# A change to a kernel

A Trainium2 kernel in raw Bass. Each change is traced through the code before it is run; then its result is given, and at the end why.

## The inputs

From the reference program:

~~~python
kernel_name = 'mk_metaformer_d4_conv_nchw256_r2_1d916c'
~~~

The reference program's inputs, by name, type and shape:

~~~text
x: float32 [8, 128, 32, 32]
L0_conv_w_off: float32 [27, 128, 3, 3]
L0_conv_b_off: float32 [27]
L0_conv_w_conv: float32 [128, 1152]
L0_ffn_gate_w: float32 [128, 8]
L0_ffn_gate_b: float32 [8]
L0_ffn_W1: float32 [8, 128, 256]
L0_ffn_b1: float32 [8, 256]
L0_ffn_W2: float32 [8, 256, 128]
L0_ffn_b2: float32 [8, 128]
L1_conv_weight: float32 [128, 128, 3, 3]
L1_conv_bias: float32 [128]
L1_ffn_W_gat: float32 [128, 16]
L1_ffn_att_src: float32 [4, 4]
L1_ffn_att_dst: float32 [4, 4]
L1_ffn_b_gat: float32 [16]
L1_ffn_ln_gamma: float32 [16]
L1_ffn_ln_beta: float32 [16]
L1_ffn_W1: float32 [4, 128, 256]
L1_ffn_b1: float32 [4, 256]
L1_ffn_W2: float32 [4, 256, 128]
L1_ffn_b2: float32 [4, 128]
L1_ffn_edge_index: int32 [2, 524288]
L2_conv_W_in: float32 [128, 512]
L2_conv_conv_w: float32 [256, 1, 4]
L2_conv_conv_b: float32 [256]
L2_conv_W_x: float32 [256, 40]
L2_conv_W_dt: float32 [8, 256]
L2_conv_b_dt: float32 [256]
L2_conv_A_log: float32 [256, 16]
L2_conv_D: float32 [256]
L2_conv_W_out: float32 [256, 128]
L2_ffn_router_w: float32 [8, 128]
L2_ffn_w1: float32 [8, 128, 128]
L2_ffn_b1: float32 [8, 128]
L2_ffn_w2: float32 [8, 128, 128]
L2_ffn_b2: float32 [8, 128]
L3_conv_W: float32 [128, 128, 3, 3]
L3_ffn_gate_w: float32 [128, 8]
L3_ffn_gate_b: float32 [8]
L3_ffn_w1: float32 [8, 128, 512]
L3_ffn_b1: float32 [8, 512]
L3_ffn_w2: float32 [8, 512, 128]
L3_ffn_b2: float32 [8, 128]
~~~

## The kernel

This version passes the check below. Parts that the changes do not touch are left out, as marked.

~~~python
from contextlib import ExitStack
import numpy as np
import concourse.bass as bass
from concourse import mybir
FP32 = mybir.dt.float32
I32 = mybir.dt.int32
U32 = mybir.dt.uint32
BF16 = mybir.dt.bfloat16
ALU = mybir.AluOpType
ACT = mybir.ActivationFunctionType
AX = mybir.AxisListType
P = 128
IMAGES, SIDE = 8, 32
POS = SIDE * SIDE
TOKENS = IMAGES * POS
BLK = 512
BLOCKS = TOKENS // BLK
TILES = TOKENS // P
PADDED = SIDE + 2
TAPS = 9
HUGE = 1.0e30
class Link:
    def __init__(self, eng, sem, base=0, apart=False):
        self.eng, self.sem, self.base, self.n, self.apart = eng, sem, base, 0, apart
    def __call__(self, ins):
        self.n += 1
        ins.then_inc(self.sem, 1)
        self.eng.wait_ge(self.sem, self.base + self.n)
        if self.apart:
            self.eng.nop(nofuse=True)
class Core:
    def __init__(self, nc, a, ctx):
        self.nc, self.a, self.ctx, self.sems = nc, a, ctx, []
# ... lines 34 to 41 stand in the diff
    def sem(self, name):
        self.sems.append(self.nc.alloc_semaphore(name=name))
        return self.sems[-1]
    def release(self):
        self.nc.clear_and_free_semaphores(self.sems)
        self.nc.all_engine_barrier()
        self.sems = []
    def image(self, b):
        return self.pad[:, :].rearrange("p (b y x) -> p b y x", b=IMAGES, y=PADDED)[:, b, :, :]
def start(K):
    nc, a = K.nc, K.a
    x_in, const = K.sem("x_in"), K.sem("constants_in")
    with nc.Block() as block:
        @block.sync
        def _(sp):
            for b in range(IMAGES):
                sp.dma_start(K.x[:, b * POS:(b + 1) * POS], a["x"][b].rearrange("c y x -> c (y x)")).then_inc(x_in, 16)
            sp.dma_start(K.ident[:, :], a["identity"]).then_inc(const, 16)
            sp.wait_ge(x_in, 16 * IMAGES)
            sp.wait_ge(const, 16)
# ... lines 62 to 68 stand in the diff
    with nc.Block() as block:
        @block.sync
        def _(sp):
            for b in range(IMAGES):
                sp.dma_start(a["out"][b].rearrange("c y x -> c (y x)"), K.x[:, b * POS:(b + 1) * POS]).then_inc(stored, 16)
            sp.wait_ge(stored, 16 * IMAGES)
# ... lines 75 to 148 stand in the diff
        rhs = K.image(i)[:, 16 * h + ky:16 * h + ky + 16, kx:kx + SIDE]
        last = pe.matmul(out, weights[:, t, :], rhs, start=(t == 0), stop=(t == TAPS - 1))
    return last
def conv_residual(K, tag, weight, bias=None):
    nc = K.nc
    loaded, w_ready, conv_done, added = K.sem(tag + "_w_loaded"), K.sem(tag + "_w_ready"), K.sem(tag + "_conv_done"), K.sem(tag + "_added")
    chain = K.sem(tag + "_chain")
    extreme, reduced = K.sem(tag + "_extreme"), K.sem(tag + "_reduced")
    with ExitStack() as ctx:
# ... lines 158 to 160 left out
        acc = K.bank[0:2]
        with nc.Block() as block:
            @block.sync
            def _(sp):
                sp.dma_start(w[:, :, :], weight).then_inc(loaded, 16)
                if bias is not None:
                    sp.dma_start(bt[:, :], bias).then_inc(loaded, 16)
            @block.gpsimd
            def _(pool):
                if bias is not None:
                    pool.wait_ge(extreme, 1)
                    pool.partition_all_reduce(s[:, 2:4], s[:, 0:2], P, bass.bass_isa.ReduceOp.max).then_inc(reduced, 1)
            @block.tensor
            def _(pe):
                pe.wait_ge(w_ready, 1)
                with pe.Fori(0, IMAGES) as i:
                    for h in range(2):
                        pe.wait_ge(added, i * 2 + h + 1)
                        conv_taps(pe, K, i, h, acc[h][:, :], w).then_inc(conv_done, 1)
            @block.vector
            def _(dve):
# ... lines 182 to 185 left out
                else:
                    link = Link(dve, chain)
                    flat = w[:, :, :].rearrange("p t o -> p (t o)")
# ... lines 189 to 203 left out
                    dve.tensor_scalar(flat, flat, s[:, 5:6], s[:, 4:5], ALU.subtract, ALU.mult).then_inc(w_ready, 1)
                dve.sem_inc(added, 2)
                with dve.Fori(0, IMAGES) as i:
                    for h in range(2):
                        dve.wait_ge(conv_done, i * 2 + h + 1)
                        blk = K.x[:, bass.ds(i * POS + h * BLK, BLK)]
                        dve.scalar_tensor_tensor(blk, acc[h][:, :], bt[:, 0:1], blk, ALU.add, ALU.add).then_inc(added, 1)
DY_ROWS, DX_ROWS, MASK_ROWS, OFF_ROWS = 0, TAPS, 2 * TAPS, 3 * TAPS
CHUNKS = POS // P
ANCHORS = SIDE + 1
CORNERS = 4
def deformable(K, tag):
    nc, a = K.nc, K.a
    sem = lambda name: K.sem(f"{tag}_{name}")
    SLOTS = 4
# ... lines 219 to 234 stand in the diff
        neg_qy, neg_qx, b_off = sb("neg_qy", [P, CHUNKS]), sb("neg_qx", [P, 1]), sb("b_off", [P, OFF_ROWS])
        base, zero = sb("base", [P, CHUNKS, OFF_ROWS]), sb("zero", [ANCHORS, P])
        img, flat = sb("img", [P, POS]), sb("flat", [OFF_ROWS, POS])
        tok = sb("tok", [P, CHUNKS, P])
        rows = [sb(f"rows{r}", [P, TAPS, CORNERS, P]) for r in range(SLOTS)]
        sums = [sb(f"sums{j}", [P, TAPS, P]) for j in range(2)]
        zt = [sb(f"zt{j}", [P, TAPS, GROUP * P]) for j in range(2)]
        off = sb("off", [P, CHUNKS, OFF_ROWS])
        mask = sb("mask", [P, CHUNKS, TAPS])
        clip, near, over, dist = [sb(n, [P, CHUNKS, 2 * TAPS]) for n in ("clip", "near", "over", "dist")]
        whole = sb("whole", [P, CHUNKS, 2 * TAPS], I32)
# ... lines 246 to 267 stand in the diff
                        sp.dma_start(grid[1 - dy:1 - dy + SIDE, dx * SIDE, c, :], zero[0:SIDE, :]).then_inc(table_in[b % 2], 16)
# ... lines 269 to 277 stand in the diff
                for n in range(N):
                    b, k, r = n // CHUNKS, n % CHUNKS, n % SLOTS
                    if k == 0:
# ... lines 281 to 287 stand in the diff
                                                in_offset=bass.IndirectOffsetOnAxis(ap=idx[b % 2][:, k * TAPS + t:k * TAPS + t + 1], axis=0)).then_inc(rows_in[r], 16)
            @block.tensor
            def _(pe):
# ... lines 291 to 313 stand in the diff
                        pe.wait_ge(tok_out, b * HALF + q)
                    for j in range(2):
                        at = (2 * q + j) * P
# ... lines 317 to 342 stand in the diff
            @block.scalar
            def _(act):
                act.preload_act_table_set("sigmoid_and_others")
                def tokens(b, q):
# ... lines 347 to 353 stand in the diff
                        act.wait_ge(table_in[(b - 1) % 2], ((b - 1) // 2 + 1) * IMAGE_STORES)
                    act.copy(tok[:, 2 * q:2 * q + 2, :].rearrange("p k c -> p (k c)"), tok_bank[:, 0:2 * P]).then_inc(tok_out, 1)
                def masks(b):
                    act.wait_ge(off_taken, b + 1)
# ... lines 358 to 390 stand in the diff
                def take_image(b):
                    if b:
# ... lines 393 to 399 stand in the diff
                link(dve.tensor_tensor(base[:, :, :], base[:, :, :], b_off[:, :].unsqueeze(1).broadcast_to([P, CHUNKS, OFF_ROWS]), ALU.add))
                def places(b):
# ... lines 402 to 408 stand in the diff
                    dve.wait_ge(off_taken, b + 1)
                    link(dve.tensor_scalar(clip[:, :, :], at, -2.0, float(SIDE + 1), ALU.max, ALU.min))
                    link(dve.tensor_copy(whole[:, :, :], clip[:, :, :]))
                    link(dve.tensor_copy(near[:, :, :], whole[:, :, :]))
                    link(dve.tensor_tensor(over[:, :, :], near[:, :, :], clip[:, :, :], ALU.is_gt))
# ... lines 414 to 416 left out
                    if b >= 2:
                        dve.wait_ge(rows_in[SLOTS - 1], (b - 1) * (CHUNKS // SLOTS) * GATHERS)
# ... lines 419 to 422 left out
                    link(dve.tensor_scalar(over[:, :, :], dist[:, :, :], -1.0, None, ALU.add))
                    dve.tensor_scalar(hat0[:, :, :], hat0[:, :, :], -1.0, 0.0, ALU.add, ALU.min)
                    link(dve.scalar_tensor_tensor(hat1[:, :, :], over[:, :, :], -1.0, over[:, :, :], ALU.mult, ALU.max))
                    link(dve.tensor_scalar(hat1[:, :, :], hat1[:, :, :], -1.0, 0.0, ALU.add, ALU.min))
                    dve.wait_ge(masked, b + 1)
# ... lines 428 to 437 stand in the diff
                    blk = K.x[:, h * GROUP * P:(h + 1) * GROUP * P]
                    dve.tensor_tensor(blk, blk, out_bank, ALU.add).then_inc(added, 1)
                places(0)
                take_image(1)
                for n in range(N):
                    b, k, r = n // CHUNKS, n % CHUNKS, n % SLOTS
# ... lines 444 to 456 stand in the diff
                            take_image(b + 2)
                    if n % GROUP == 1 and n > GROUP:
                        residual(n // GROUP - 1)
                residual(N // GROUP - 1)
# ... lines 461 to 467 left out
def moe(K, tag, E, F, kind, names):
# ... lines 469 to 473 left out
    loaded = s("loaded")
    R = 3 * E
    with ExitStack() as ctx:
        sb = lambda n, shape, dt=FP32: ctx.enter_context(nc.sbuf_tensor(f"{tag}_{n}", shape, dt))
# ... lines 478 to 483 left out
        with ExitStack() as inner:
# ... lines 485 to 493 left out
            logits, shifted, exped, chain = s("logits"), s("shifted"), s("exped"), s("chain")
            gated, turned, copied, idx_in = s("gated"), s("turned"), s("copied"), s("idx_in")
# ... lines 496 to 528 left out
                def _(act):
                    act.wait_ge(shifted, 1)
                    act.activation(p[:, :, :], tmp[:, :, :], ACT.Exp).then_inc(exped, 1)
                    n = 0
                    for _, dst in turns:
                        for g in range(BLOCKS):
                            act.wait_ge(turned, n + 1)
                            act.copy(dst[:, g * BLK:(g + 1) * BLK], K.bank[1 + n % 2][0:R, :]).then_inc(copied, 1)
                            n += 1
# ... lines 538 to 610 left out
        gate_spread, hid_ready, act_done, hid_gated, y_ready, added, ychain = (
# ... lines 612 to 615 left out
            def _(sp):
                sp.dma_start(w2[:, :, :], w2d.rearrange("e (c f) d -> f (e c) d", f=P)).then_inc(w2_in, 16)
# ... lines 618 to 641 left out
            def _(act):
                if kind != "first":
                    act.preload_act_table_set("gelu_and_others")
                act.wait_ge(wload, 16 * 5)
                with act.Fori(0, IMAGES) as i:
                    for h in range(2):
                        n = i * 2 + h
                        for k in range(STEPS):
                            act.wait_ge(hid_ready, n * STEPS + k + 1)
                            act.activation(hid[k % 3][:, :], h_bank[k % 3][:, :], ACT.Relu if kind == "first" else ACT.Gelu, bias=b1[:, k:k + 1]).then_inc(act_done, 1)
# ... lines 652 to 684 left out
D_INNER, D_STATE, D_CONV, DT_RANK = 256, 16, 4, 8
# ... lines 686 to 697 left out
def state_space(K, tag):
    nc, a = K.nc, K.a
    sem = lambda name: K.sem(f"{tag}_{name}")
# ... lines 701 to 705 left out
    loaded, const_ready, diag_ready, chain = sem("loaded"), sem("const_ready"), sem("diag_ready"), sem("chain_act")
    xm_made, conv_made, rows_made, dt_made, gate_made, out_made = [
        sem(n) for n in ("xm_made", "conv_made", "rows_made", "dt_made", "gate_made", "out_made")]
    xm_ready, raw_ready, xs_ready, rows_ready, logged, dt_ready = [
        sem(n) for n in ("xm_ready", "raw_ready", "xs_ready", "rows_ready", "logged", "dt_ready")]
# ... lines 711 to 713 left out
        sem(n) for n in ("rows_stored", "dtx_ready", "fed", "decay_ready", "scanned", "carried")]
    c_spread, weighted_dve, weighted_pool, summed_dve, summed_pool, y_out = [
        sem(n) for n in ("c_spread", "weighted_dve", "weighted_pool", "summed_dve", "summed_pool", "y_out")]
# ... lines 717 to 726 left out
    with ExitStack() as ctx:
        sb = lambda n, shape, dt=FP32: ctx.enter_context(nc.sbuf_tensor(f"{tag}_{n}", shape, dt))
# ... lines 729 to 745 left out
        y_bank, c_bank, bank = K.bank[4:6], K.bank[6], K.bank[7]
        both = lambda t: t[:, :].unsqueeze(1).broadcast_to([P, HALVES, BLK])
        piece = lambda c: slice(c * BLK, (c + 1) * BLK)
        grid = lambda t: t.rearrange("p (y x) -> p y x", x=SIDE)
        with nc.Block() as block:
            @block.sync
            def _(sp):
# ... lines 753 to 760 left out
                def image(i):
                    for d in range(DIRECTIONS):
                        g, j = i * DIRECTIONS + d, d % 2
                        sp.wait_ge(rows_stored, (g + 1) * 16)
                        for k in range(UNITS):
# ... lines 766 to 769 left out
                            if m >= 0 and m % D_STATE in POOL_STATES:
                                n = by_pool(0, m)
                                sp.wait_ge(weighted_pool, by_pool(g, m) + 1)
                                row = D_STATE + m % D_STATE
# ... lines 774 to 782 left out
            def _(pool):
# ... lines 784 to 803 left out
                def image(i, first=False):
# ... lines 805 to 843 left out
            def _(pe):
# ... lines 845 to 885 left out
                def image(i, first=False):
# ... lines 887 to 1148 left out
LANE = 128
CHUNK = P * LANE
EC = EDGES // CHUNK
# ... lines 1152 to 1154 left out
ROW = HEADS * (1 + EXPERTS1)
STATE = HEADS * (2 + EXPERTS1)
NODE_BITS, EDGE_BITS, LANE_BITS = 13, 19, 7
# ... lines 1158 to 1173 left out
    low = 1 << bit
# ... lines 1175 to 1183 left out
        last = dve.tensor_tensor(b[:, :, d, :, 1, :], x, z, ALU.min if d else ALU.max)
# ... lines 1185 to 1187 left out
    sem = lambda name: K.sem(f"{tag}_{name}")
    loaded, steps, turned, moved = sem("edges_loaded"), sem("steps"), sem("turned"), sem("moved")
# ... lines 1190 to 1198 left out
            def _(sp):
                for j in range(2):
                    sp.dma_start(raw[j][:, :], a["L1_ffn_edge_index"][j].rearrange("(p f) -> p f", p=P)).then_inc(loaded, 16)
                sp.dma_start(sign[:, :], a["sort_sign"]).then_inc(loaded, 16)
                sp.wait_ge(zeros_made, 1)
                for table in tables:
                    n, width = EDGES // P // ZERO_ROWS, ZERO_ROWS * table.shape[1]
                    sp.dma_start(table.rearrange("(p n e) f -> p n (e f)", p=P, n=n), zeros[:, 0:width].unsqueeze(1).broadcast_to([P, n, width])).then_inc(cleared, 16)
                sp.wait_ge(cleared, 16 * len(tables))
            @block.gpsimd
            def _(pool):
                pool.memset(zeros, 0.0).then_inc(zeros_made, 1)
# ... lines 1211 to 1241 left out
            def _(act):
                cur, turns = 0, 0
                for what, layout, bit, direction, k in plan:
                    if what == "turn":
                        for q in (2, 3):
                            act.wait_ge(turned, 4 * turns + q + 1)
                            move(act, True, layout, k, q, keys[1 - cur]).then_inc(moved, 1)
                        turns += 1
                    cur = 1 - cur
# ... lines 1251 to 1283 left out
def graph_attention(K, tag):
    nc, a = K.nc, K.a
    sem = lambda name: K.sem(f"{tag}_{name}")
# ... lines 1287 to 1290 left out
    with ExitStack() as ctx:
        sb = lambda n, shape, dt=FP32: ctx.enter_context(nc.sbuf_tensor(f"{tag}_{n}", shape, dt))
# ... lines 1293 to 1296 left out
        with ExitStack() as outer:
# ... lines 1298 to 1301 left out
            with ExitStack() as inner:
                keys = [inner.enter_context(nc.sbuf_tensor(f"{tag}_keys{j}", [P, COLS], FP32)) for j in range(2)]
# ... lines 1304 to 1311 left out
        sb = lambda n, shape, dt=FP32: ctx.enter_context(K.nc.sbuf_tensor(f"{tag}_{n}", shape, dt))
        self.src_idx, self.dstf, self.node_rows, self.dst_rows = src_idx, dstf, node_rows, dst_rows
        self.idx = [sb(f"idx{j}", [P, LANE + 1], I32) for j in range(2)]
        self.rows = [sb(f"rows{j}", [P, LANE, HEADS, 1 + EXPERTS1]) for j in range(2)]
# ... lines 1316 to 1327 left out
def busy_chunks(eng, chunks, known=None):
# ... lines 1329 to 1331 left out
def count_edges(K, tag, keys, lo, src_idx, dstf, count, first, end, chunks, sources):
    nc, a = K.nc, K.a
    sem = lambda name: K.sem(f"{tag}_{name}")
    chain, loaded, hot_ready, hot_used, bank_free, added, summed = sem("chain"), sem("loaded"), sem("hot_ready"), sem("hot_used"), sem("bank_free"), sem("added"), sem("summed")
    all_ones, counted_real, chunks_known = sem("all_ones"), sem("counted_real"), sem("chunks_known")
    G = 16
# ... lines 1338 to 1340 left out
        sb = lambda n, shape, dt=FP32: ctx.enter_context(nc.sbuf_tensor(f"{tag}_{n}", shape, dt))
        hi = keys
        iota, below = sb("iota", [P, P]), sb("below", [P, P])
        ones, zero = sb("ones", [P, P]), sb("zero", [P, TILES])
# ... lines 1345 to 1349 left out
            def _(sp):
                sp.dma_start(iota[:, :], a["column_number"]).then_inc(loaded, 16)
                sp.dma_start(below[:, :], a["strictly_below"]).then_inc(loaded, 16)
            @block.gpsimd
            def _(pool):
                for j in range(2):
                    pool.wait_ge(sources.idx_ready, j + 1)
                    pool.nop(nofuse=True)
                    sources.gather(pool, j)
# ... lines 1359 to 1429 left out
def node_tables(K, tag, h, asrc, adst, node_rows, dst_rows):
    nc, a = K.nc, K.a
    sem = lambda name: K.sem(f"{tag}_{name}")
    loaded, made, chain, stored = sem("loaded"), sem("made"), sem("chain"), sem("stored")
    HE = HEADS * EXPERTS1
    with ExitStack() as ctx:
        sb = lambda n, shape, dt=FP32: ctx.enter_context(nc.sbuf_tensor(f"{tag}_{n}", shape, dt))
# ... lines 1437 to 1440 left out
            def _(sp):
                sp.dma_start(w[:, :], a["L1_ffn_W_gat"]).then_inc(loaded, 16)
                sp.dma_start(att[:, :, :], a["L1_ffn_att"]).then_inc(loaded, 16)
                sp.wait_ge(chain, 6)
                sp.dma_start(node_rows.rearrange("(t p) f -> p t f", p=P), h[:, :, :, :].rearrange("p t a b -> p t (a b)")).then_inc(stored, 16)
                sp.dma_start(dst_rows.rearrange("(t p) f -> p t f", p=P), adst[:, :, :]).then_inc(stored, 16)
                sp.wait_ge(stored, 16 * 2)
            @block.tensor
            def _(pe):
                pe.wait_ge(loaded, 32)
                for t in range(TILES):
                    last = pe.matmul(K.pair[0][:, t * HE:(t + 1) * HE], K.pad[:, t * P:(t + 1) * P], w[:, :], start=True, stop=True)
                last.then_inc(made, 1)
# ... lines 1454 to 1467 left out
    sem = lambda name: K.sem(f"{tag}_{name}")
    chain, placed = sem("chain"), sem("placed")
# ... lines 1470 to 1474 left out
            def _(dve):
                link = Link(dve, chain)
                link(dve.tensor_scalar(t[:, :], count[:, :], 0.0, float(SCAT_SKIP), ALU.is_equal, ALU.mult))
                link(dve.tensor_tensor(idx[:, :], t[:, :], first[:, :], ALU.add))
            @block.gpsimd
            def _(pool):
                pool.wait_ge(chain, 2)
                for n in range(TILES):
                    pool.indirect_dma_start(out=dst_at_start, out_offset=bass.IndirectOffsetOnAxis(ap=idx[:, n:n + 1], axis=0),
                                            in_=adst[:, n, :], in_offset=None, bounds_check=EDGES - 1, oob_is_err=False).then_inc(placed, 16)
                pool.wait_ge(placed, 16 * TILES)
def edge_pass(K, tag, dstf, dst_at_start, edge_rows, runs, chunks, sources):
    nc = K.nc
    sem = lambda name: K.sem(f"{tag}_{name}")
    W = 1 + EXPERTS1
    rows, begin, rows_in, first_in = sources.rows, sources.begin, sources.rows_in, sources.first_in
    start_in, used, chain = [sem("start_in0"), sem("start_in1")], sem("used"), sem("chain")
    exp_in, exp_out, stored = sem("exp_in"), sem("exp_out"), [sem("stored0"), sem("stored1")]
    with ExitStack() as ctx:
        sb = lambda n, shape, dt=FP32: ctx.enter_context(nc.sbuf_tensor(f"{tag}_{n}", shape, dt))
# ... lines 1495 to 1537 left out
            def _(act):
                busy = busy_chunks(act, chunks)
                with act.Fori(0, EC // 2) as i:
                    for j in range(2):
                        c = i * 2 + j
                        with act.If(busy > c):
                            act.wait_ge(exp_in, c + 1)
                            act.activation(ex[j][:, :, :, :], ex[j][:, :, :, :], ACT.Exp).then_inc(exp_out, 1)
                        with act.Else():
                            act.nop()
# ... lines 1548 to 1599 left out
def join_runs(K, tag, runs, run_rows):
    nc = K.nc
    sem = lambda name: K.sem(f"{tag}_{name}")
    turned, taken, chain, exp_in, exp_out, back, laid, stored = (
        sem("turned"), sem("taken"), sem("chain"), sem("exp_in"), sem("exp_out"), sem("back"), sem("laid"), sem("stored"))
    with ExitStack() as ctx:
        t = [ctx.enter_context(nc.sbuf_tensor(f"{tag}_{n}", [ROW, RUNS], FP32)) for n in ("top", "sums", "firsts", "lasts")]
        run_top = ctx.enter_context(nc.sbuf_tensor(f"{tag}_run_top", [ROW, RUNS + 1], FP32))
        top, sums, firsts, lasts = t
# ... lines 1609 to 1664 left out
            def _(sp):
                sp.wait_ge(laid, 2)
                sp.dma_start(run_rows.rearrange("(c p) a -> p c a", p=P), runs[:, :, 0:2, :].rearrange("p c s a -> p c (s a)")).then_inc(stored, 16)
                sp.wait_ge(stored, 16)
def node_scores(K, tag, count, first, end, h, asrc, adst, edge_rows, run_rows):
    nc, a = K.nc, K.a
    sem = lambda name: K.sem(f"{tag}_{name}")
    chain, loaded, idx_ready, ends_in, runs_in, exp_in, exp_out, root_in, root_out = [
        sem(n) for n in ("chain", "loaded", "idx_ready", "ends_in", "runs_in", "exp_in", "exp_out", "root_in", "root_out")]
    W, HE = 1 + EXPERTS1, HEADS * EXPERTS1
    with ExitStack() as ctx:
        sb = lambda n, shape, dt=FP32: ctx.enter_context(nc.sbuf_tensor(f"{tag}_{n}", shape, dt))
# ... lines 1677 to 1679 left out
        er, cr = sb("edge", [P, TILES, HEADS, 1 + W]), sb("run", [P, TILES, 2, HEADS, W])
        top, w = sb("top", [P, TILES, HEADS]), sb("w", [P, 3, TILES, HEADS])
        agg, sq = sb("agg", [P, TILES, HE]), sb("sq", [P, TILES, HE])
        epsilon = sb("epsilon", [P, 1])
        with nc.Block() as block:
            @block.sync
            def _(sp):
                sp.dma_start(gat[:, :, :], a["L1_ffn_gat"]).then_inc(loaded, 16)
            @block.gpsimd
            def _(pool):
                pool.wait_ge(idx_ready, 2)
                for t in range(TILES):
                    pool.indirect_dma_start(out=er[:, t, :, :].rearrange("p a b -> p (a b)"), out_offset=None, in_=edge_rows,
                                            in_offset=bass.IndirectOffsetOnAxis(ap=end_idx[:, t:t + 1], axis=0)).then_inc(ends_in, 16)
                    pool.indirect_dma_start(out=cr[:, t, :, :, :].rearrange("p s a b -> p (s a b)"), out_offset=None, in_=run_rows,
                                            in_offset=bass.IndirectOffsetOnAxis(ap=run_idx[:, t:t + 1], axis=0)).then_inc(runs_in, 16)
            @block.scalar
            def _(act):
                act.wait_ge(exp_in, 1)
                act.activation(w[:, :, :, :], w[:, :, :, :], ACT.Exp).then_inc(exp_out, 1)
                act.wait_ge(root_in, 1)
                act.activation(stat2[:, :], stat2[:, :], ACT.Sqrt, bias=epsilon[:, 0:1], scale=1.0 / HE).then_inc(root_out, 1)
# ... lines 1702 to 1755 left out
        K = Core(nc, a, ctx)
# ... lines 1757 to 1781 left out
    w_off, b_off = v["L0_conv_w_off"].transpose(1, 2, 3, 0).reshape(P, TAPS, 3 * TAPS), v["L0_conv_b_off"]
# ... lines 1783 to 1785 left out
    for to, src, at in ((DY_ROWS, 0, y), (DX_ROWS, TAPS, x), (MASK_ROWS, 2 * TAPS, 0 * x)):
# ... lines 1787 to 1827 left out
~~~

## The check

Each version is built for the chip and then run in the instruction-level simulator with its race detector on. The run must end, and the outputs must be finite and agree with the reference within bounds. A version can fail by a data race, a semaphore race, a deadlock, NaN or inf, wrong values, a read of memory that it has not written, or a refusal by the build. The simulator fills memory that was never written with NaN and refuses most reads of bytes that still belong to an earlier tile.

## Change 1, to the kernel above

~~~diff
--- before.py
+++ after.py
@@ -34,8 +34,8 @@
         self.x = ctx.enter_context(nc.sbuf_tensor("x_act", [P, TOKENS], FP32))
         self.pad = ctx.enter_context(nc.sbuf_tensor("normed", [P, IMAGES * PADDED * PADDED], FP32))
         self.ident = ctx.enter_context(nc.sbuf_tensor("identity", [P, P], FP32))
-        self.ones = ctx.enter_context(nc.sbuf_tensor("ones_row", [1, P], FP32))
         self.mean = ctx.enter_context(nc.sbuf_tensor("mean_matrix", [P, P], FP32))
+        self.centre = ctx.enter_context(nc.sbuf_tensor("centre_matrix", [P, P], FP32))
         self.scores = ctx.enter_context(nc.sbuf_tensor("scores", [P, TILES, 4], FP32))
         self.pair = [ctx.enter_context(nc.psum_tensor(f"banks{i}", [P, 2 * BLK], FP32)) for i in range(4)]
         self.bank = [self.pair[i // 2][:, (i % 2) * BLK:(i % 2 + 1) * BLK] for i in range(8)]
@@ -62,7 +62,8 @@
         @block.vector
         def _(dve):
             dve.memset(K.mean[:, :], 1.0 / P)
-            dve.memset(K.ones[:, :], 1.0)
+            dve.wait_ge(const, 16)
+            dve.tensor_scalar(K.centre[:, :], K.ident[:, :], -1.0 / P, None, ALU.add)
 def finish(K):
     nc, a = K.nc, K.a
     stored = K.sem("stored")
@@ -75,74 +76,64 @@
 def layernorm(K, tag, eps, padded):
     nc = K.nc
     sem = lambda name: K.sem(f"{tag}_{name}")
-    mean_ready, centred, squared, var_ready, row_ready = sem("mean_ready"), sem("centred"), sem("squared"), sem("var_ready"), sem("row_ready")
-    dealt, rooted, inverted, gathered, spread, normed, zeroed = (
-        sem("dealt"), sem("rooted"), sem("inverted"), sem("gathered"), sem("spread"), sem("normed"), sem("zeroed"))
-    TURN = 4
-    def columns(i, h):
-        return bass.ds(i * (TURN * BLK) + h * BLK, BLK)
-    def view(i, h):
+    centred, squared, var_ready, logged, inverted, normed, eps_set = (
+        sem("centred"), sem("squared"), sem("var_ready"), sem("logged"), sem("inverted"), sem("normed"), sem("eps_set"))
+    PAIRS = 2
+    TURNS = BLOCKS // (2 * PAIRS)
+    def columns(i, q, h):
+        return bass.ds(i * (PAIRS * POS) + q * POS + h * BLK, BLK)
+    def view(i, q):
         if padded:
-            return K.image(i * 2 + h // 2)[:, 1 + 16 * (h % 2):17 + 16 * (h % 2), 1:1 + SIDE]
-        return K.pad[:, columns(i, h)]
+            return K.image(i * PAIRS + q)[:, 1:1 + SIDE, 1:1 + SIDE]
+        return K.pad[:, bass.ds(i * (PAIRS * POS) + q * POS, POS)]
     def grid(t):
         return t.rearrange("p (y x) -> p y x", x=SIDE) if padded else t
     with ExitStack() as ctx:
-        sq = [ctx.enter_context(nc.sbuf_tensor(f"{tag}_sq{h}", [P, BLK], FP32)) for h in range(TURN)]
-        row = ctx.enter_context(nc.sbuf_tensor(f"{tag}_row", [1, TOKENS], FP32))
-        deal = ctx.enter_context(nc.sbuf_tensor(f"{tag}_deal", [P, TILES + 1], FP32))
-        mean, var, scale = K.bank[0:4], K.bank[4:8], K.bank[0:4]
+        sq = [ctx.enter_context(nc.sbuf_tensor(f"{tag}_sq{q}", [P, POS], FP32)) for q in range(PAIRS)]
+        root = [ctx.enter_context(nc.sbuf_tensor(f"{tag}_root{q}", [P, POS], FP32)) for q in range(PAIRS)]
+        epsilon = ctx.enter_context(nc.sbuf_tensor(f"{tag}_eps", [P, 1], FP32))
+        centre, var = K.pair[0:2], K.pair[2:4]
         with nc.Block() as block:
-            @block.sync
-            def _(sp):
-                sp.wait_ge(row_ready, BLOCKS)
-                sp.dma_start(deal[:, 0:TILES], row[:, :].rearrange("o (p t) -> o p t", p=P)).then_inc(dealt, 16)
-                sp.wait_ge(inverted, 1)
-                sp.dma_start(row[:, :].rearrange("o (p t) -> o p t", p=P), deal[:, 0:TILES]).then_inc(gathered, 16)
             @block.tensor
             def _(pe):
-                with pe.Fori(0, BLOCKS // TURN) as i:
-                    for h in range(TURN):
-                        pe.matmul(mean[h][:, :], K.mean[:, :], K.x[:, columns(i, h)], start=True, stop=True).then_inc(mean_ready, 1)
-                    for h in range(TURN):
-                        pe.wait_ge(squared, i * TURN + h + 1)
-                        pe.matmul(var[h][0:1, :], K.mean[:, 0:1], sq[h][:, :], start=True, stop=True).then_inc(var_ready, 1)
-                pe.wait_ge(gathered, 16)
-                with pe.Fori(0, BLOCKS // TURN) as i:
-                    for h in range(TURN):
-                        pe.wait_ge(normed, i * TURN + h + 1)
-                        pe.nop()
-                        pe.matmul(scale[h][:, :], K.ones[0:1, :], row[:, columns(i, h)], start=True, stop=True).then_inc(spread, 1)
+                with pe.Fori(0, TURNS) as i:
+                    for q in range(PAIRS):
+                        pe.wait_ge(normed, i * PAIRS + q + 1)
+                        for h in range(2):
+                            last = pe.matmul(centre[q][:, h * BLK:(h + 1) * BLK], K.centre[:, :], K.x[:, columns(i, q, h)], start=True, stop=True)
+                        last.then_inc(centred, 1)
+                    for q in range(PAIRS):
+                        pe.wait_ge(squared, i * PAIRS + q + 1)
+                        for h in range(2):
+                            last = pe.matmul(var[q][:, h * BLK:(h + 1) * BLK], K.mean[:, :], sq[q][:, h * BLK:(h + 1) * BLK], start=True, stop=True)
+                        last.then_inc(var_ready, 1)
             @block.scalar
             def _(act):
-                act.preload_act_table_set("sqrt_and_others")
-                with act.Fori(0, BLOCKS // TURN) as i:
-                    for h in range(TURN):
-                        act.wait_ge(centred, i * TURN + h + 1)
-                        act.activation(grid(sq[h][:, :]), view(i, h), ACT.Square).then_inc(squared, 1)
-                    for h in range(TURN):
-                        act.wait_ge(var_ready, i * TURN + h + 1)
-                        act.activation(row[:, columns(i, h)], var[h][0:1, :], ACT.Copy).then_inc(row_ready, 1)
-                act.wait_ge(dealt, 16)
-                act.wait_ge(zeroed, 1)
-                act.activation(deal[:, 0:TILES], deal[:, 0:TILES], ACT.Sqrt, bias=deal[:, TILES:TILES + 1]).then_inc(rooted, 1)
+                act.preload_act_table_set("natural_log_exp_and_others")
+                act.wait_ge(eps_set, 1)
+                with act.Fori(0, TURNS) as i:
+                    for q in range(PAIRS):
+                        act.wait_ge(centred, i * PAIRS + q + 1)
+                        act.activation(sq[q][:, :], centre[q][:, :], ACT.Square).then_inc(squared, 1)
+                    for q in range(PAIRS):
+                        act.wait_ge(var_ready, i * PAIRS + q + 1)
+                        act.activation(root[q][:, :], var[q][:, :], ACT.Ln, bias=epsilon[:, 0:1]).then_inc(logged, 1)
+                    for q in range(PAIRS):
+                        act.wait_ge(logged, i * PAIRS + q + 1)
+                        act.activation(root[q][:, :], root[q][:, :], ACT.Exp, scale=-0.5).then_inc(inverted, 1)
             @block.vector
             def _(dve):
-                dve.memset(deal[:, TILES:TILES + 1], eps).then_inc(zeroed, 1)
+                dve.sem_inc(normed, PAIRS)
+                dve.memset(epsilon[:, :], eps).then_inc(eps_set, 1)
                 if padded:
-                    dve.memset(K.pad[:, :], 0.0).then_inc(zeroed, 1)
-                    dve.wait_ge(zeroed, 2)
-                dve.sem_inc(normed, TURN)
-                with dve.Fori(0, BLOCKS // TURN) as i:
-                    for h in range(TURN):
-                        dve.wait_ge(mean_ready, i * TURN + h + 1)
-                        dve.tensor_tensor(view(i, h), grid(K.x[:, columns(i, h)]), grid(mean[h][:, :]), ALU.subtract).then_inc(centred, 1)
-                dve.wait_ge(rooted, 1)
-                dve.reciprocal(deal[:, 0:TILES], deal[:, 0:TILES]).then_inc(inverted, 1)
-                with dve.Fori(0, BLOCKS // TURN) as i:
-                    for h in range(TURN):
-                        dve.wait_ge(spread, i * TURN + h + 1)
-                        dve.tensor_tensor(view(i, h), view(i, h), grid(scale[h][:, :]), ALU.mult).then_inc(normed, 1)
+                    borders = K.pad[:, :].rearrange("p (b y x) -> p b y x", b=IMAGES, y=PADDED)
+                    for edge in (0, PADDED - 1):
+                        dve.memset(borders[:, :, edge, :], 0.0)
+                        dve.memset(borders[:, :, 1:PADDED - 1, edge], 0.0)
+                with dve.Fori(0, TURNS) as i:
+                    for q in range(PAIRS):
+                        dve.wait_ge(inverted, i * PAIRS + q + 1)
+                        dve.tensor_tensor(view(i, q), grid(centre[q][:, :]), grid(root[q][:, :]), ALU.mult).then_inc(normed, 1)
 def conv_taps(pe, K, i, h, out, weights):
     for t in range(TAPS):
         ky, kx = t // 3, t % 3
@@ -219,16 +210,18 @@
     N = IMAGES * CHUNKS
     HALF = CHUNKS // 2
     GROUP = 2
+    THIRDS = 3
+    LAST = CORNERS - 1
     IMAGE_STORES = 16 * CORNERS * (CHUNKS + 2)
     GATHERS = 16 * TAPS
     tables = [nc.dram_tensor(f"{tag}_table{b}", (ANCHORS * ANCHORS, CORNERS * P), FP32, kind="Internal").ap() for b in range(IMAGES)]
-    loaded, zero_made = sem("loaded"), sem("zero_made")
+    w_off_in, loaded, zero_made = sem("w_off_in"), sem("loaded"), sem("zero_made")
     img_ready, off_conved, off_flat, off_made, off_taken, masked, idx_ready, weights = (
         sem("img_ready"), sem("off_conved"), sem("off_flat"), sem("off_made"), sem("off_taken"), sem("masked"), sem("idx_ready"), sem("weights"))
     tok_turned, tok_out, table_in = sem("tok_turned"), sem("tok_out"), [sem(f"table_in{j}") for j in range(2)]
     rows_in = [sem(f"rows_in{r}") for r in range(SLOTS)]
-    scaled, low_done, summed, turned, z_out, conved, added, chain = (
-        sem("scaled"), sem("low_done"), sem("summed"), sem("turned"), sem("z_out"), sem("conved"), sem("added"), sem("chain"))
+    scaled, corner_in, summed, turned, z_out, conved, added, chain = (
+        sem("scaled"), sem("corner_in"), sem("summed"), sem("turned"), sem("z_out"), sem("conved"), sem("added"), sem("chain"))
     with ExitStack() as ctx:
         sb = lambda n, shape, dt=FP32: ctx.enter_context(nc.sbuf_tensor(f"{tag}_{n}", shape, dt))
         w_off, w_conv = sb("w_off", [P, TAPS, OFF_ROWS]), sb("w_conv", [P, TAPS * P])
@@ -246,22 +239,25 @@
         hat0, hat1 = sb("hat0", [P, CHUNKS, 2 * TAPS]), sb("hat1", [P, CHUNKS, 2 * TAPS])
         line = sb("line", [P, CHUNKS, TAPS])
         idx = [sb(f"idx{j}", [P, CHUNKS * TAPS], I32) for j in range(2)]
-        w_top = [sb(f"w_top{j}", [P, CHUNKS, TAPS, 2]) for j in range(2)]
-        eight, ninth = K.pair[0][:, :].rearrange("p (t n) -> p t n", n=P), K.bank[2][:, 0:P]
-        out_bank, tok_bank, off_conv = K.bank[3][:, 0:GROUP * P], K.bank[4], K.bank[5][0:OFF_ROWS, :]
-        off_bank = K.bank[6][:, 0:CHUNKS * OFF_ROWS].rearrange("p (k r) -> p k r", r=OFF_ROWS)
-        w_low = [K.bank[7][:, j * 256:j * 256 + CHUNKS * TAPS * 2].rearrange("p (k t x) -> p k t x", t=TAPS, x=2) for j in range(2)]
+        weight = [sb(f"weight{j}", [P, CHUNKS, TAPS, CORNERS]) for j in range(2)]
+        acc = [K.bank[g][:, 0:THIRDS * P].rearrange("p (t d) -> p t d", d=P) for g in range(THIRDS)]
+        z_bank = [K.bank[3 + j][:, 0:THIRDS * P].rearrange("p (t n) -> p t n", n=P) for j in range(2)]
+        out_bank, tok_bank, off_conv = K.bank[5][:, 0:GROUP * P], K.bank[6], K.bank[7][0:OFF_ROWS, :]
+        off_bank = K.bank[7][:, 0:CHUNKS * OFF_ROWS].rearrange("p (k r) -> p k r", r=OFF_ROWS)
+        grids = [table.rearrange("(y x) (c d) -> y x c d", x=ANCHORS, d=P) for table in tables]
+        def store(eng, b, k, c):
+            y0, x0 = 4 * k + 1 - c // 2, 1 - c % 2
+            eng.dma_start(grids[b][y0:y0 + 4, x0:x0 + SIDE, c, :], tok[:, k, :]).then_inc(table_in[b % 2], 16)
         with nc.Block() as block:
             @block.sync
             def _(sp):
-                for to, src in ((w_off, "L0_conv_w_off"), (w_conv, "L0_conv_w_conv")):
-                    sp.dma_start(to[:, :, :] if to is w_off else to[:, :], a[src]).then_inc(loaded, 16)
-                for to, src in ((neg_qy, "neg_qy"), (neg_qx, "neg_qx")):
+                sp.dma_start(w_off[:, :, :], a["L0_conv_w_off"]).then_inc(w_off_in, 16)
+                for to, src in ((neg_qy, "neg_qy"), (neg_qx, "neg_qx"), (w_conv, "L0_conv_w_conv")):
                     sp.dma_start(to[:, :], a[src]).then_inc(loaded, 16)
                 sp.dma_start(b_off[:, :], a["L0_conv_b_off"].rearrange("r o -> o r").broadcast_to([P, OFF_ROWS])).then_inc(loaded, 16)
                 sp.wait_ge(zero_made, 1)
                 for b in range(IMAGES):
-                    grid = tables[b].rearrange("(y x) (c d) -> y x c d", x=ANCHORS, d=P)
+                    grid = grids[b]
                     for c in range(CORNERS):
                         dy, dx = c // 2, c % 2
                         sp.dma_start(grid[dy * SIDE, :, c, :], zero[:, :]).then_inc(table_in[b % 2], 16)
@@ -269,9 +265,8 @@
                     for q in range(HALF):
                         sp.wait_ge(tok_out, b * HALF + q + 1)
                         for k in (2 * q, 2 * q + 1):
-                            for c in range(CORNERS):
-                                y0, x0 = 4 * k + 1 - c // 2, 1 - c % 2
-                                sp.dma_start(grid[y0:y0 + 4, x0:x0 + SIDE, c, :], tok[:, k, :]).then_inc(table_in[b % 2], 16)
+                            for c in range(CORNERS if b else 2):
+                                store(sp, b, k, c)
             @block.gpsimd
             def _(pool):
                 pool.memset(zero[:, :], 0.0).then_inc(zero_made, 1)
@@ -281,7 +276,7 @@
                         pool.wait_ge(idx_ready, b + 1)
                         pool.wait_ge(table_in[b % 2], (b // 2 + 1) * IMAGE_STORES)
                     if n >= SLOTS:
-                        pool.wait_ge(summed, n - SLOTS + 1)
+                        pool.wait_ge(summed, THIRDS * (n - SLOTS + 1))
                     pool.nop(nofuse=True)
                     for t in range(TAPS):
                         pool.indirect_dma_start(out=rows[r][:, t, :, :].rearrange("p c d -> p (c d)"), out_offset=None, in_=tables[b],
@@ -291,23 +286,22 @@
                 def offsets(b, h):
                     if h or b:
                         pe.wait_ge(off_flat, 2 * b + h)
+                    if h == 0 and b:
+                        pe.wait_ge(off_taken, b)
                     for t in range(TAPS):
                         at = K.image(b)[:, 16 * h + t // 3:16 * h + t // 3 + 16, t % 3:t % 3 + SIDE]
                         last = pe.matmul(off_conv, w_off[:, t, :], at, start=(t == 0), stop=(t == TAPS - 1))
                     last.then_inc(off_conved, 1)
-                def turn_offsets(b, h):
-                    pe.wait_ge(off_flat, 2 * b + h + 1)
-                    if b:
-                        pe.wait_ge(off_taken, b)
-                    for k in range(HALF):
-                        at = (h * HALF + k) * P
-                        last = pe.transpose(off_bank[:, h * HALF + k, :], flat[:, at:at + P], K.ident[0:OFF_ROWS, 0:OFF_ROWS])
+                def turn_offsets(b):
+                    pe.wait_ge(off_flat, 2 * b + 2)
+                    for k in range(CHUNKS):
+                        last = pe.transpose(off_bank[:, k, :], flat[:, k * P:(k + 1) * P], K.ident[0:OFF_ROWS, 0:OFF_ROWS])
                     last.then_inc(off_made, 1)
                 def front(b, q):
-                    if q in (1, 2):
-                        turn_offsets(b, q - 1)
                     if q in (0, 1):
                         offsets(b, q)
+                    if q == 2:
+                        turn_offsets(b)
                     if q == 0:
                         pe.wait_ge(img_ready, b + 1)
                     if b * HALF + q:
@@ -317,26 +311,28 @@
                         last = pe.transpose(tok_bank[:, j * P:(j + 1) * P], img[:, at:at + P], K.ident[:, :])
                     last.then_inc(tok_turned, 1)
                 def contract(h):
-                    pe.wait_ge(z_out, GROUP * h + GROUP)
+                    pe.wait_ge(z_out, THIRDS * GROUP * (h + 1))
                     if h:
                         pe.wait_ge(added, h)
                     for t in range(TAPS):
                         last = pe.matmul(out_bank, w_conv[:, t * P:(t + 1) * P], zt[h % 2][:, t, :], start=(t == 0), stop=(t == TAPS - 1))
                     last.then_inc(conved, 1)
-                pe.wait_ge(loaded, 80)
+                pe.wait_ge(w_off_in, 16)
                 for q in range(HALF):
                     front(0, q)
+                pe.wait_ge(loaded, 64)
                 for n in range(N):
                     b, k = n // CHUNKS, n % CHUNKS
                     if k < HALF and b + 1 < IMAGES:
                         front(b + 1, k)
-                    pe.wait_ge(summed, n + 1)
-                    if n:
-                        pe.wait_ge(z_out, n)
-                    for t in range(TAPS):
-                        to = eight[:, t, :] if t < TAPS - 1 else ninth
-                        last = pe.transpose(to, sums[n % 2][:, t, :], K.ident[:, :])
-                    last.then_inc(turned, 1)
+                    for g in range(THIRDS):
+                        m = THIRDS * n + g
+                        pe.wait_ge(summed, m + 1)
+                        if m >= 2:
+                            pe.wait_ge(z_out, m - 1)
+                        for j in range(THIRDS):
+                            last = pe.transpose(z_bank[m % 2][:, j, :], sums[n % 2][:, THIRDS * g + j, :], K.ident[:, :])
+                        last.then_inc(turned, 1)
                     if n % GROUP == 0 and n:
                         contract(n // GROUP - 1)
                 contract(N // GROUP - 1)
@@ -347,7 +343,7 @@
                     if q in (0, 1):
                         act.wait_ge(off_conved, 2 * b + q + 1)
                         if b and q == 0:
-                            act.wait_ge(off_made, 2 * b)
+                            act.wait_ge(off_made, b)
                         act.copy(flat[:, q * BLK:(q + 1) * BLK], off_conv).then_inc(off_flat, 1)
                     act.wait_ge(tok_turned, b * HALF + q + 1)
                     if b and q == 0:
@@ -358,33 +354,43 @@
                     if b:
                         act.wait_ge(weights, b)
                     act.activation(mask[:, :, :], off[:, :, MASK_ROWS:MASK_ROWS + TAPS], ACT.Sigmoid).then_inc(masked, 1)
-                def turned_out(n):
-                    h = n // GROUP
-                    act.wait_ge(turned, n + 1)
+                def first_corner(n, g):
+                    b, k, r = n // CHUNKS, n % CHUNKS, n % SLOTS
+                    if n:
+                        act.wait_ge(summed, THIRDS * (n - 1) + g + 1)
+                    for j in range(THIRDS):
+                        t = THIRDS * g + j
+                        last = act.mul(acc[g][:, j, :], rows[r][:, t, 0, :], weight[b % 2][:, k, t, 0:1])
+                    last.then_inc(scaled, 1)
+                def turned_out(n, g):
+                    m, h = THIRDS * n + g, n // GROUP
+                    act.wait_ge(turned, m + 1)
                     if h >= 2:
                         act.wait_ge(conved, h - 1)
                     at = slice((n % GROUP) * P, (n % GROUP + 1) * P)
-                    act.copy(zt[h % 2][:, 0:TAPS - 1, at], eight)
-                    act.copy(zt[h % 2][:, TAPS - 1, at], ninth).then_inc(z_out, 1)
+                    act.copy(zt[h % 2][:, THIRDS * g:THIRDS * (g + 1), at], z_bank[m % 2]).then_inc(z_out, 1)
                 for q in range(HALF):
                     tokens(0, q)
+                    act.wait_ge(tok_out, q + 1)
+                    for k in (2 * q, 2 * q + 1):
+                        for c in (2, 3):
+                            store(act, 0, k, c)
                 masks(0)
                 for n in range(N):
                     b, k, r = n // CHUNKS, n % CHUNKS, n % SLOTS
-                    if k < HALF and b + 1 < IMAGES:
-                        tokens(b + 1, k)
                     if k == HALF + 1 and b + 1 < IMAGES:
                         masks(b + 1)
                     if k == 0:
                         act.wait_ge(weights, b + 1)
                     act.wait_ge(rows_in[r], (n // SLOTS + 1) * GATHERS)
-                    for t in range(TAPS):
-                        for x in range(2):
-                            last = act.mul(rows[r][:, t, x, :], rows[r][:, t, x, :], w_top[b % 2][:, k, t, x:x + 1])
-                    last.then_inc(scaled, 1)
-                    if n:
-                        turned_out(n - 1)
-                turned_out(N - 1)
+                    for g in range(THIRDS):
+                        first_corner(n, g)
+                        if n:
+                            turned_out(n - 1, g)
+                    if k < HALF and b + 1 < IMAGES:
+                        tokens(b + 1, k)
+                for g in range(THIRDS):
+                    turned_out(N - 1, g)
             @block.vector
             def _(dve):
                 link = Link(dve, chain)
@@ -393,7 +399,7 @@
                         dve.wait_ge(tok_turned, b * HALF)
                     dve.tensor_copy(img[:, :].rearrange("p (y x) -> p y x", x=SIDE), K.image(b)[:, 1:1 + SIDE, 1:1 + SIDE]).then_inc(img_ready, 1)
                 take_image(0)
-                dve.wait_ge(loaded, 80)
+                dve.wait_ge(loaded, 64)
                 dve.tensor_scalar(base[:, :, DY_ROWS:DY_ROWS + TAPS], neg_qy[:, :].unsqueeze(2).broadcast_to([P, CHUNKS, TAPS]), -1.0, None, ALU.mult)
                 dve.tensor_scalar(base[:, :, DX_ROWS:DX_ROWS + TAPS], neg_qx[:, :].unsqueeze(2).broadcast_to([P, CHUNKS, TAPS]), -1.0, None, ALU.mult)
                 link(dve.memset(base[:, :, MASK_ROWS:MASK_ROWS + TAPS], 0.0))
@@ -402,7 +408,7 @@
                     j = b % 2
                     at = off[:, :, 0:2 * TAPS]
                     y, x = slice(DY_ROWS, DY_ROWS + TAPS), slice(DX_ROWS, DX_ROWS + TAPS)
-                    dve.wait_ge(off_made, 2 * b + 2)
+                    dve.wait_ge(off_made, b + 1)
                     if b:
                         dve.wait_ge(masked, b)
                     dve.tensor_tensor(off[:, :, :], off_bank, base[:, :, :], ALU.add).then_inc(off_taken, 1)
@@ -428,10 +434,10 @@
                     dve.tensor_tensor(hat0[:, :, y], hat0[:, :, y], mask[:, :, :], ALU.mult)
                     link(dve.tensor_tensor(hat1[:, :, y], hat1[:, :, y], mask[:, :, :], ALU.mult))
                     if b >= 2:
-                        dve.wait_ge(scaled, (b - 1) * CHUNKS)
-                    for to, hy in ((w_top[j][:, :, :, :], hat0), (w_low[j], hat1)):
-                        for n, hx in enumerate((hat0, hat1)):
-                            last = dve.tensor_tensor(to[:, :, :, n], hy[:, :, y], hx[:, :, x], ALU.mult)
+                        dve.wait_ge(scaled, THIRDS * CHUNKS * (b - 1))
+                    for c in range(CORNERS):
+                        hy, hx = (hat0, hat1)[c // 2], (hat0, hat1)[c % 2]
+                        last = dve.tensor_tensor(weight[j][:, :, :, c], hy[:, :, y], hx[:, :, x], ALU.mult)
                     last.then_inc(weights, 1)
                 def residual(h):
                     dve.wait_ge(conved, h + 1)
@@ -444,13 +450,21 @@
                     if k == 0:
                         dve.wait_ge(weights, b + 1)
                     dve.wait_ge(rows_in[r], (n // SLOTS + 1) * GATHERS)
-                    low = rows[r][:, :, 2:4, :]
-                    dve.tensor_tensor(low, low, w_low[b % 2][:, k, :, :].unsqueeze(3).broadcast_to([P, TAPS, 2, P]), ALU.mult).then_inc(low_done, 1)
-                    dve.wait_ge(low_done, n + 1)
-                    dve.wait_ge(scaled, n + 1)
-                    if n >= 2:
-                        dve.wait_ge(turned, n - 1)
-                    dve.tensor_reduce(sums[n % 2][:, :, :], rows[r][:, :, :, :].rearrange("p t c d -> p t d c"), AX.X, ALU.add).then_inc(summed, 1)
+                    for g in range(THIRDS):
+                        m = THIRDS * n + g
+                        dve.wait_ge(scaled, m + 1)
+                        if n >= 2:
+                            dve.wait_ge(turned, m - 2 * THIRDS + 1)
+                        for c in range(1, CORNERS):
+                            for j in range(THIRDS):
+                                t = THIRDS * g + j
+                                if c > 1:
+                                    dve.wait_ge(corner_in, (m * (LAST - 1) + c - 2) * THIRDS + j + 1)
+                                to = acc[g][:, j, :] if c < LAST else sums[n % 2][:, t, :]
+                                last = dve.scalar_tensor_tensor(to, rows[r][:, t, c, :], weight[b % 2][:, k, t, c:c + 1], acc[g][:, j, :], ALU.mult, ALU.add)
+                                if c < LAST:
+                                    last.then_inc(corner_in, 1)
+                        last.then_inc(summed, 1)
                     if k == HALF and b + 1 < IMAGES:
                         places(b + 1)
                         if b + 2 < IMAGES:
~~~

### Trace

1. Hunks in order.
 - Core: `K.ones` leaves, `K.centre` [P,P] enters.
 - start: DVE waits `const` and writes `K.centre`.
 - layernorm: rewritten with `centre` = pairs 0-1, `var` = pairs 2-3, SBUF `sq`, `root`, `epsilon`, and new semaphores.
 - deformable setup: `w_off_in` splits from `loaded`; `corner_in` replaces `low_done`; `weight` replaces `w_top`/`w_low`. Banks become: `acc` 0-2, `z_bank` 3-4, `out_bank` 5, `tok_bank` 6, `off_conv` and `off_bank` both 7.
 - SP/ACT: ACT issues corners 2 and 3 of image 0.
 - Pool: the `summed` wait is scaled by 3.
 - PE: `turn_offsets` becomes one call, transposes go by thirds.
 - ACT: `first_corner`, `turned_out(n, g)`, and `tokens` moved to the end of the trip.
 - DVE: weights in one buffer, three multiply-adds per tap.

2. start. `dve.wait_ge(const, 16)` precedes the read of `K.ident`, and the identity DMA is the only increment of `const`. The identity minus 1/128 is symmetric, so its product with x is x minus the mean. `K.mean` was already published by the end of this Block with no semaphore, and `K.centre` goes the same way. No printed line still uses `K.ones`; the left-out lines cannot be judged.

3. layernorm trips. TURNS = 16/4 = 4, two images per trip, columns `i*2048 + q*1024 + h*512`, which covers 8192. DVE first adds 2 to `normed`. Trip 0 needs 1 and 2. Trip 1, q=0 needs 3, reached only when the first DVE multiply has finished reading `centre[0]` and `root[0]`. The last trip needs 7 and 8, and increments supply 2+6 by then. No deadlock appears.

4. Are `sq`, `root` and `var` reused safely? Square of trip 1 follows `centred`. Before that ACT had waited `var_ready` of trip 0, so the matmul has read `sq`. `root[q]` is rewritten after PE waited `normed`, which reaches ACT through `centred`. `var[q]` is rewritten after `squared` of the next trip, behind the Ln, whose completion ACT waited with `logged`. Exp on `root` waits `logged` too. All are ordered.

5. Operands of layernorm. Each matmul writes 512 fp32, one bank. ACT and DVE read 1024 columns over two banks; the Trainium skill's advanced-details page permits one instruction to read several PSUM banks. The DVE multiply has one PSUM input, `centre[q]`, and one SBUF input. Ln with bias eps, then Exp with scale -0.5, gives (var+eps)^-0.5. `epsilon` is guarded by `eps_set`. The border memsets cover rows 0 and 33, and columns 0 and 33 of rows 1..32, disjoint from the interior writes. SBUF use falls, since the 32 KiB `row` is gone.

6. Loads. `loaded` now has neg_qy, neg_qx, w_conv and b_off: 64, matching both waits. `w_off` has its own wait of 16 before `front(0, q)`. `w_conv` is first read in `contract`, after PE waits 64.

7. Does bank 7 collide between `off_conv` (27 partitions, 512 columns) and `off_bank` (216 columns)? `turn_offsets` waits `off_flat` 2b+2, so ACT has copied both halves. DVE reads after `off_made` b+1. The next `offsets(b,0)` carries `pe.wait_ge(off_taken, b)`. `flat` is rewritten after `off_made` b, the single increment of the previous image. Every hand-over is fenced.

8. Table stores. Image 0: 8 zero stores, 16 from SP (c 0,1), 16 from ACT (c 2,3): 40×16 = 640 = IMAGE_STORES. ACT waits `tok_out` q+1 on its own copy first. Rows written by the zero stores and data stores are disjoint. Could image 2's zero stores fill image 0's count? SP issues them after `tok_out` 8, and `tokens(1,0)` has waited `table_in[0]` at 640, after gathers of chunk 0 arrived. That closes it.

9. Corner sum. ACT writes `acc[g]` in PSUM as fp32 after `summed` 3(n-1)+g+1, so DVE has finished that bank. DVE waits `scaled` m+1. `corner_in` grows by 6 per m: c=1 gives 6m+j+1, and c=2 waits (2m)·3+j+1, the same; c=3 waits 6m+3+j+1, given by c=2. At m=191 the last value is 1152, all reached. Each multiply-add has one PSUM tensor input (`acc`), one SBUF input and a [P,1] SBUF scalar, all from partition 0. Corner 3 lands in `sums`; for n≥2 the wait is `turned` m-5, which is chunk n-2, same third. Correct.

10. Weights. `weight[j]` for image b is rewritten after `scaled` 24(b-1), all ACT reads through image b-2. DVE's own reads of that image came earlier in its queue, and they were waited through `corner_in`, corner 3 too: it precedes multiply-adds of image b-1 whose `corner_in` DVE waited before `places(b)`. Corner c uses hat c//2 in y and c%2 in x, matching the stores' dy and dx.

11. Gather slots. Chunk n waits `summed` 3(n-3), which is the end of chunk n-4. That DVE third followed `scaled`, so ACT's reads are over as well.

12. Do the thirds form a cycle? PE (n,2) waits `z_out` 3n+1, which is `turned_out(n,0)` in ACT's trip n+1, behind `first_corner(n+1,0)`. That needs DVE (n,0) and the rows of n+1, not PE (n,2). At n=3: ACT does corner (3,0), out (2,0) on turned 7, corner (3,1), out (2,1), corner (3,2), out (2,2). PE (2,0) needs z_out 5, PE (2,1) needs 6, PE (2,2) needs 7, all supplied earlier in that order. DVE (3,g) needs `turned` 4..6 from chunk 1.

13. Moved `tokens`. Trip 8b: PE runs `front(b+1,0)` before waiting for `summed`, so ACT's late `tokens(b+1,0)` finds its data; PE's `front(b+1,1)` needs its `off_flat`, available at ACT's trip end. At k=5 `masks(b+1)` waits `off_taken` b+2, from `places` after DVE's k=4, which needs `off_made` b+2 from k=2. `places` then waits `masked`, issued at ACT's k=5 start. Beside the chunk's gathers (`rows_in`), ACT's k=4 needs only PE k=3 and DVE k=3. No cycle.

14. Output. `contract(h)` waits `z_out` 6(h+1), both chunks in `zt`. `turned_out` waits `conved` h-1 before reusing `zt`. The tail: PE (63,2) needs 190 and `contract(31)` needs 192; ACT's final loop gives 190, 191, 192. `residual(31)` follows `conved` 32.

15. SBUF during deformable: about 72,320 B resident plus 129,116 B local, 201,436 B against roughly 212,992 usable. It fits.

16. Weighing. No printed line yields a fault. The riskiest new access is the shared bank 7, closed by `pe.wait_ge(off_taken, b)` and `pe.wait_ge(off_flat, 2 * b + 2)`; next is the `acc` bank passed between ACT and DVE, closed by `summed` and `scaled`. What remains is a hidden use of `K.ones`. The forecast is a pass.

Verdict before the run: it passes the check (chance of passing: 87 in 100).

### Result

The version passed the check. It also gave the right result on a Trainium2 chip.

## Why change 1 passed

A near version deadlocked:

~~~text
DeadlockException: Deadlock detected!
simulate(): machine quiescent with 56 timeline(s) still parked — deadlock:
  core 0 I-2502: parked on SemWait { wait: SyncWait { sync_type: semaphore, id: 132, ant_name: Some("l0c_z_out"), wait_mode: sem_ge_imm, wait_value: Some(1), wait_reg: None }, receive_overhead_ns: 29 }
  core 0 I-272: parked on SemWait { wait: SyncWait { sync_type: semaphore, id: 121, ant_name: Some("l0c_tok_out"), wait_mode: sem_ge_imm, wait_value: Some(6), wait_reg: None }, receive_overhead_ns: 0 }
[cut]
~~~

From that version to this one:

~~~diff
--- before.py
+++ after.py
@@ -379,6 +379,4 @@
                 for n in range(N):
                     b, k, r = n // CHUNKS, n % CHUNKS, n % SLOTS
-                    if k < HALF and b + 1 < IMAGES:
-                        tokens(b + 1, k)
                     if k == HALF + 1 and b + 1 < IMAGES:
                         masks(b + 1)
@@ -390,4 +388,6 @@
                         if n:
                             turned_out(n - 1, g)
+                    if k < HALF and b + 1 < IMAGES:
+                        tokens(b + 1, k)
                 for g in range(THIRDS):
                     turned_out(N - 1, g)
~~~

The easiest place to break was the order of work in ACT's trip. PE now waits inside a chunk: `if m >= 2: pe.wait_ge(z_out, m - 1)`. At n=0, g=2 it needs `z_out` 1, which only `turned_out(0, 0)` supplies, in ACT's trip 1.

In the near version that trip began with `tokens(1, 1)`, which waits `off_conved` 4. That increment comes from PE's `front(1, 1)`, at the top of PE's trip 1 and so behind the wait for `z_out` 1. The two queues wait on each other. The message fits: I-2502, likely PE, is parked on `l0c_z_out` at 1, and I-272, likely SP, on `l0c_tok_out` at 6, the count that `tokens(1, 1)` would give.

In this version `turned_out(n - 1, g)` runs for all thirds before `tokens(b + 1, k)`. PE gets `z_out` 1, finishes chunk 0 and reaches `front(1, 1)`.

The original kernel had `tokens` first, protected by PE waiting `z_out` n in trip n only after that trip's `front`.

The rule is the code's: waits hold up everything behind them on an in-order queue. The Trainium skill's PSUM page calls ScalarE's queue strict FIFO and has matmuls start in program order.

The trace in hindsight. The forecast was right. Step 12 decided it: `z_out` 3n+1 for PE (n,2) comes from `turned_out(n,0)`, behind `first_corner(n+1,0)`, which does not need PE (n,2). Step 13 closed the moved `tokens` call. Neither step traced `tokens` standing first, which is the cycle the near version met, and step 16 ranked the shared bank 7 and the `acc` bank as the riskiest accesses instead. The recounted values hold, among them 640, 1152, 190 and 201,436 B. Steps 2 and 16 left a hidden use of `K.ones` open; the passing run settles that doubt. The chip result was also right.

To carry over. When a producer's wait is moved inside a unit of work, list what its partner queue does before the awaited increment, and check that none of it needs work the producer issues after that wait.
